# A change to a kernel

A Trainium2 kernel in raw Bass. Each change is traced through the code before it is run; then its result is given, and at the end why.

## The inputs

From the reference program:

~~~python
kernel_name = 'mk_gnn_resnorm_d4_gnn_r16_9bc49c'
~~~

The reference program's inputs, by name, type and shape:

~~~text
x: float32 [3125, 128]
src: int32 [50000]
dst: int32 [50000]
edge_attr_128: float32 [50000, 128]
edge_weight: float32 [50000]
L0_gnn_W1: float32 [128, 128]
L0_gnn_b1: float32 [128]
L0_gnn_W2: float32 [128, 128]
L0_gnn_b2: float32 [128]
L0_gnn_W3: float32 [128, 128]
L0_gnn_b3: float32 [128]
L1_gnn_weight_l: float32 [128, 128]
L1_gnn_weight_r: float32 [128, 128]
L1_gnn_att: float32 [1, 4, 32]
L1_gnn_bias: float32 [128]
L2_gnn_W_f: float32 [384, 128]
L2_gnn_b_f: float32 [128]
L2_gnn_W_s: float32 [384, 128]
L2_gnn_b_s: float32 [128]
L3_gnn_conv_W: float32 [10, 128, 128]
L3_gnn_conv_b: float32 [10, 128]
L3_gnn_ln_g: float32 [10, 128]
L3_gnn_ln_b: float32 [10, 128]
L3_gnn_res_W: float32 [128, 128]
L3_gnn_res_b: float32 [128]
L3_gnn_res_g: float32 [128]
L3_gnn_res_beta: float32 [128]
~~~

## The kernel

This version passes the check below. Parts that the changes do not touch are left out, as marked.

~~~python
import numpy as np
import concourse.bass as bass
from concourse import mybir
F32 = mybir.dt.float32
I32 = mybir.dt.int32
BF16 = mybir.dt.bfloat16
F32R = mybir.dt.float32r
ALU = mybir.AluOpType
ACT = mybir.ActivationFunctionType
AX = mybir.AxisListType
N = 3125
E = 50000
# ... lines 13 to 96 left out
        before = c["h_t"][0:ER, 2 * EC:3 * EC].bitcast(I32)
# ... lines 98 to 603 left out
KP = NU + NS - 1
KP += -KP % 32
NPB = KP // PQ
# ... lines 607 to 620 left out
        self.after = sb("pairs_up_to_tile", [NS - 1, 1])
# ... lines 622 to 1368 left out
def attention(nc, c, d, att, rows, acc, meanwhile):
    from contextlib import ExitStack
    with ExitStack() as ctx:
# ... lines 1372 to 1425 left out
        LATE, AHEAD = NPB + 2 - BEHIND, 2
# ... lines 1427 to 1429 left out
        def _(pool):
            for b in range(NPB):
# ... lines 1432 to 1436 left out
            for b in range(NPB - HOLD, NPB):
# ... lines 1438 to 1443 left out
        def _(sp):
            with nc.allow_non_contiguous_dma(reason="one value to a partition"):
                sp.dma_start(att_c[:, :], att.rearrange("o h f -> (h f) o")).then_inc(s_in, 16)
            for b in range(NPB):
# ... lines 1448 to 1460 left out
            for b in range(NPB - 4, NPB):
# ... lines 1462 to 1465 left out
        def _(pe):
# ... lines 1467 to 1531 left out
            for i in range(NPB + BEHIND + 1):
# ... lines 1533 to 1536 left out
                if 2 <= i <= NPB + 1:
# ... lines 1538 to 1544 left out
                if 1 <= i < NPB:
                    keep_busy(i - 1)
                if i < NPB:
                    terms(i)
        @block.scalar
        def _(act):
# ... lines 1551 to 1601 left out
            for i in range(NPB + BEHIND):
# ... lines 1603 to 1608 left out
                if 1 <= i <= NPB:
# ... lines 1610 to 1614 left out
                if 0 <= i - BEHIND + AHEAD < NPB:
# ... lines 1616 to 1618 left out
        def _(dve):
# ... lines 1620 to 1692 left out
            def merge(b):
                tile = four(nc, dve, c["pair_tile"], b, NS - 1)
                s = b // PER_SB
                dve.wait_ge(s_A, b + 1)
                carries = b % PER_SB == 0 and b
                if carries:
                    dve.wait_ge(s_sl, s + 1)
                    dve.wait_ge(s_O, PQ * b)
                    for w in range(2):
                        heads = acc[:, w, bass.ds(tile[0], 1), :].rearrange("r o (h f) -> r (o h) f", h=HEADS)
                        vec.tensor_tensor(heads, heads, scale[:, :].unsqueeze(2).to_broadcast([T, HEADS, HW]), ALU.mult).then_inc(s_rs, 1)
                for q in range(PQ):
                    k = b * PQ + q
                    dve.wait_ge(s_O, k - 1) if k >= 2 else dve.wait_ge(s_cl, 1)
                    if carries and q < 2:
                        dve.wait_ge(s_rs, 2 * s)
                    o = acc[:, q % 2, bass.ds(tile[q], 1), :].rearrange("r o f -> r (o f)")
                    vec.tensor_tensor(o, o, sums(b)[0:T, q // 2, (q % 2) * SW:(q % 2 + 1) * SW], ALU.add).then_inc(s_O, 1)
            onehots_t(0)
            for i in range(NPB + BEHIND + 1):
                if BEHIND <= i < NPB + BEHIND:
                    message(i - BEHIND)
                if 1 <= i <= NPB:
# ... lines 1716 to 1720 left out
                if i + 1 < NPB:
# ... lines 1722 to 1726 left out
                if i > BEHIND:
                    merge(i - BEHIND - 1)
# ... lines 1729 to 1745 left out
def bridge_and_gate(nc, c, d, br, acc, rows, ea, w_f, w_s, ly, room):
    from contextlib import ExitStack
    with ExitStack() as ctx:
# ... lines 1749 to 1792 left out
        names = ("weights_loaded", "weights_negated", "sums_cleared", "onehot", "onehot_t", "edge_t", "edge_t_copied",
                 "core_sum", "core_sum_read", "core_abs", "core_exp", "log", "softplus", "gate", "messages", "pair_sums", "node_sums", "columns_summed",
# ... lines 1795 to 1809 left out
        def _(pool):
# ... lines 1811 to 1814 left out
            for b in range(NPB):
# ... lines 1816 to 1820 left out
            for b in range(NPB - 4, NPB):
                pool.wait_ge(s_g[b % 4], 16 * PQ * (b // 4 + 1))
        @block.sync
        def _(sp):
# ... lines 1825 to 1841 left out
            for b in range(4, NPB):
# ... lines 1843 to 1846 left out
            for b in range(NPB - 4, NPB):
# ... lines 1848 to 1850 left out
        def _(pe):
# ... lines 1852 to 1938 left out
            for b in range(NPB):
                if b + 2 < NPB:
                    transposes(b + 2)
                if b + 1 < NPB:
# ... lines 1943 to 1945 left out
            scatter(NPB - 1)
        @block.scalar
        def _(act):
# ... lines 1949 to 1992 left out
            for b in range(NPB):
# ... lines 1994 to 1997 left out
                if b + 2 < NPB:
# ... lines 1999 to 2005 left out
            gate(NPB - 1)
        @block.vector
        def _(dve):
# ... lines 2009 to 2046 left out
                dve.wait_ge(s_p1, g + 1)
                vec.tensor_tensor(rows[:, 2, s0:s0 + n, :], full[:, g % 3, 0:n, :], rows[:, 1, s0:s0 + n, :], ALU.subtract).then_inc(s_p2, 1)
            def copy_places(b):
                n = min(3, NPB - b) * PQ
                if b:
                    dve.wait_ge(s_oh, b)
                vec.tensor_copy(places[:, 0:n], c["pair_dst"][:, b * PQ:b * PQ + n]).then_inc(s_pl, 1)
            def onehots(b):
                dve.wait_ge(s_dr[b % 4], 16 * (b // 4 + 1))
                if b >= 2:
                    dve.wait_ge(s_z, b - 1)
                vec.tensor_scalar(oht[:, b % 2, :], dr[0:T, b % 4, :], c["lane"][0:T, 0:1], None, ALU.is_equal).then_inc(s_oht, 1)
                if b >= 4:
                    dve.wait_ge(s_A, b - 3)
                dve.wait_ge(s_pl, b // 3 + 1)
                place = places[:, b % 3 * PQ:(b % 3 + 1) * PQ]
                vec.tensor_tensor(oh[:, b % 4, :, :], c["ramp"][:, 0:T].unsqueeze(1).to_broadcast([128, PQ, T]),
                                  place.unsqueeze(2).to_broadcast([128, PQ, T]), ALU.is_equal).then_inc(s_oh, 1)
            def add(b):
                dve.wait_ge(s_z, b + 1)
                dve.wait_ge(s_g[b % 4], 16 * PQ * (b // 4 + 1))
                if b >= 2:
                    dve.wait_ge(s_sp, b - 1)
                vec.tensor_tensor(z[:, b % 2, :, :], core_of(b), xj[:, b % 4, :, :], ALU.add).then_inc(s_zr, 1)
            def softplus(b):
                dve.wait_ge(s_ln, b + 1)
                if b >= 1:
                    dve.wait_ge(s_msg, b)
                vec.scalar_tensor_tensor(sp_[:, :, :], z[:, b % 2, :, :], 0.0, core_of(b), ALU.max, ALU.add).then_inc(s_sp, 1)
            def message(b):
                dve.wait_ge(s_gt, b + 1)
                dve.wait_ge(s_oh, b + 1)
                if b >= 2:
                    dve.wait_ge(s_A, b - 1)
                vec.tensor_tensor(msg[:, b % 2, :, :], gate_of(b), sp_[:, :, D:W], ALU.mult).then_inc(s_msg, 1)
            def merge(b):
                node = four(nc, dve, c["pair_node"], b, N - T)
                dve.wait_ge(s_A, b + 1)
                for q in range(PQ):
                    k = b * PQ + q
                    dve.wait_ge(s_O, k - 1) if k >= 2 else dve.wait_ge(s_cl, 1)
                    o = (odd if q % 2 else c["h_t"])[:, bass.ds(node[q], T)]
                    vec.tensor_tensor(o, o, p_a[:, q * T:(q + 1) * T], ALU.add).then_inc(s_O, 1)
            def fold(b):
                for j, (c0, n) in enumerate(SPANS):
                    if DONE[j] == b:
                        dve.wait_ge(s_O, PQ * (b + 1))
                        cols = slice(c0, c0 + n)
                        vec.tensor_tensor(c["h_t"][:, cols], c["h_t"][:, cols], odd[:, cols], ALU.add).then_inc(s_fin, 1)
                        dve.wait_ge(s_fin, j + 1)
            normed(0)
            normed(1)
            for i in range(NG_ + 3):
                if there(i):
                    added(i)
                if there(i + 2):
                    normed(i + 2)
                if i == 0:
                    dve.wait_ge(br.s_w, br.LOADS)
                    vec.tensor_scalar(br.w[:, :, 0:D], br.w[:, :, 0:D], -1.0, None, ALU.mult).then_inc(br.s_n, 1)
                    vec.tensor_scalar(br.bias[:, 0:D], br.bias[:, 0:D], -1.0, None, ALU.mult).then_inc(br.s_n, 1)
                if i == 3:
                    dve.wait_ge(br.s_n, 2)
                if there(i - 3):
                    biased(i - 3)
                if there(i - 1):
                    scaled(i - 1)
                if i == 3:
                    dve.wait_ge(s_w, 32)
                    vec.tensor_scalar(we[:, 0:D], we[:, 0:D], -1.0, None, ALU.mult).then_inc(s_wn, 1)
                if i == 7:
                    copy_places(0)
                if i in (7, 8):
                    onehots(i - 7)
            for g in range(NG_ + 1):
                if there(g):
                    rest(g)
                if there(g - 1):
                    third_part(g - 1)
            add(0)
# ... lines 2127 to 2146 stand in the diff
            fold(NPB - 1)
def graph_network(nc, a, out):
    from contextlib import ExitStack
    c = shared_tensors(nc)
    c["sems"].begin(c)
    d = dram_scratch(nc)
    c["adj_stored"] = [c["sems"].take(f"adjacency_columns_stored_{k}") for k in range(2)]
    c["dinv_loaded"], c["dinv_stored"] = c["sems"].take("dinv_loaded"), c["sems"].take("dinv_stored")
    L = a["L3_gnn_conv_W"].shape[0]
    deep = {n: [a["L3_gnn_" + n][l] for l in range(L)] for n in ("conv_W", "conv_b", "ln_g", "ln_b")}
    layers, middle = ExitStack(), ExitStack()
    lz = Layers(nc, c, layers, "deep", deep["conv_W"] + [a["L3_gnn_res_W"]], [deep["conv_b"] + [a["L3_gnn_res_b"]], deep["ln_g"] + [a["L3_gnn_res_g"]],
                                                                              deep["ln_b"] + [a["L3_gnn_res_beta"]]], True)
    near = middle.enter_context(nc.sbuf_tensor("near_room", [128, PARTS * NS * D // 2], F32))
    rows = near[0:T, :].bitcast(BF16).rearrange("r (p s f) -> r p s f", p=PARTS, s=NS)
    with ExitStack() as held:
        sb, _ = scope(nc, held)
        columns = sb("adjacency_columns", [128, 2, NS, BW])
        c["dinv_rows"] = sb("dinv_rows", [NS, T])
        ly = Layers(nc, c, held, "gcn", [a[f"L0_gnn_W{i}"] for i in (1, 2, 3)], [[a[f"L0_gnn_b{i}"] for i in (1, 2, 3)]], False, columns)
        with ExitStack() as ctx:
            sb, _ = scope(nc, ctx)
            c["degree_parts"] = sb("degree_parts", [NS, NSP * BW])
            c["lane_words"] = sb("lane_words", [128, 4, 128 * GC])
            c["extra_bounds"] = sb("extra_bounds", [1, NSP + 1], I32)
            c["extra_cells"] = sb("extra_cells", [128, UO])
            c["extra_column"] = sb("extra_column", [1, UO], I32)
            c["extra_first"] = sb("extra_first", [1, UO], I32)
            c["extra_edge_step"] = sb("extra_edge_step", [128, GC])
            c["group_begun"] = sb("group_begun", [128, GC, UO])
            c["group_steps"] = sb("group_steps", [128, GC, 128])
            edge_lanes(nc, c, d, a["src"], a["dst"], a["edge_weight"], a["x"], columns)
            build_adjacency(nc, c, d, columns, ly)
        path = EdgePath(nc, c, d, held, a["src"], a["dst"], near)
        norm = NormTail(nc, c, held, "norm0", c["x_t"], path.work)
        gcn_layers(nc, c, d, ly, norm, path=path, tables=TablesTail(nc, c, d, held, norm, (a["L1_gnn_weight_l"], a["L1_gnn_weight_r"]), rows, near, path))
    c["sems"].end()
    wf, ws = a["L2_gnn_W_f"], a["L2_gnn_W_s"]
    with middle:
        sb, _ = scope(nc, middle)
        wide = sb("wide_room", [128, 2 * NS * HEADS * (HF + 1)])
        acc = wide[0:T, :].rearrange("r (w s f) -> r w s f", w=2, s=NS)
        br = Bridge(nc, c, middle)
        attention(nc, c, d, a["L1_gnn_att"], rows, acc,
                  lambda sp: br.load(sp, nc, wf, ws, a["L2_gnn_b_f"], a["L2_gnn_b_s"], a["L1_gnn_bias"]))
        target = sb("gate_target_rows", [T, PARTS, NS, 2 * D], BF16)
        lz.take_weights()
        bridge_and_gate(nc, c, d, br, acc, target, a["edge_attr_128"], wf, ws, lz, (near, wide))
    c["sems"].end()
    with layers as ctx:
        lz.make_ring(nc, ctx)
        branch = Residual(nc, c, ctx, L)
        gcn_layers(nc, c, d, lz, None, branch=branch, nodes=NodesNorm(nc, c, ctx, branch.sum, out), head=NormHead(nc, c, "norm2"))
_INS = ['x', 'src', 'dst', 'edge_attr_128', 'edge_weight', 'L0_gnn_W1', 'L0_gnn_b1', 'L0_gnn_W2', 'L0_gnn_b2', 'L0_gnn_W3', 'L0_gnn_b3',
        'L1_gnn_weight_l', 'L1_gnn_weight_r', 'L1_gnn_att', 'L1_gnn_bias', 'L2_gnn_W_f', 'L2_gnn_b_f', 'L2_gnn_W_s', 'L2_gnn_b_s',
        'L3_gnn_conv_W', 'L3_gnn_conv_b', 'L3_gnn_ln_g', 'L3_gnn_ln_b', 'L3_gnn_res_W', 'L3_gnn_res_b', 'L3_gnn_res_g', 'L3_gnn_res_beta']
def kernel(**inputs):
    import numpy as _np
    import concourse.bacc as _bacc
    from concourse import mybir as _mybir
    from concourse.bass_utils import run_bass_kernel_spmd as _run
    nc = _bacc.Bacc("TRN2", target_bir_lowering=False, num_devices=1)
    arrays, args = {}, {}
    for name in _INS:
        a = _np.ascontiguousarray(inputs[name])
        if name == 'edge_attr_128':
            rows = _np.zeros((E + EB, D), a.dtype)
            rows[:E] = a
            a = rows
        arrays[f"in_{name}_dram"] = a
        args[name] = nc.dram_tensor(f"in_{name}_dram", a.shape, _mybir.dt.from_np(a.dtype), kind="ExternalInput").ap()
    out = nc.dram_tensor("out_dram", (N, D), F32, kind="ExternalOutput").ap()
    graph_network(nc, args, out)
    r = _run(nc, [arrays], core_ids=[0])
    return r.results[0]["out_dram"]
~~~

## The check

Each version is built for the chip and then run in the instruction-level simulator with its race detector on. The run must end, and the outputs must be finite and agree with the reference within bounds. A version can fail by a data race, a semaphore race, a deadlock, NaN or inf, wrong values, a read of memory that it has not written, or a refusal by the build. The simulator fills memory that was never written with NaN and refuses most reads of bytes that still belong to an earlier tile.

## Change 1, to the kernel above

~~~diff
--- before.py
+++ after.py
@@ -2127,20 +2127,19 @@
             for b in range(NPB):
                 if b >= 1:
                     softplus(b - 1)
+                if b >= 2:
+                    merge(b - 2)
+                    fold(b - 2)
+                if b % 3 == 1 and b + 2 < NPB:
+                    copy_places(b + 2)
                 if b + 2 < NPB:
                     onehots(b + 2)
                 if b >= 1:
                     message(b - 1)
                 if b + 1 < NPB:
                     add(b + 1)
-                else:
-                    softplus(b)
-                if b >= 1:
-                    merge(b - 1)
-                if 1 <= b < NPB - 1:
-                    fold(b - 1)
-                if b % 3 == 0 and b + 3 < NPB:
-                    copy_places(b + 3)
+            softplus(NPB - 1)
+            merge(NPB - 2)
             message(NPB - 1)
             fold(NPB - 2)
             merge(NPB - 1)
~~~

### Trace

1. The diff, hunk by hunk, all in the vector engine's main loop of `bridge_and_gate`.
 - Added after `softplus(b - 1)`: `if b >= 2: merge(b - 2); fold(b - 2)`. These touch PSUM `p_a`, SBUF `odd` and `c["h_t"]`, and semaphores s_A, s_O, s_cl, s_fin.
 - Added before `onehots`: `if b % 3 == 1 and b + 2 < NPB: copy_places(b + 2)`. It touches `places`, s_oh, s_pl.
 - Removed: `else: softplus(b)`, `merge(b - 1)`, the guarded `fold(b - 1)`, and `copy_places(b + 3)` at `b % 3 == 0`.
 - Added after the loop: `softplus(NPB - 1)` and `merge(NPB - 2)`, ahead of the unchanged tail.

2. Coverage by hand. Old merges in the loop: b-1 for b = 1..NPB-1, giving 0..NPB-2. New: b-2 for b = 2..NPB-1, giving 0..NPB-3, then `merge(NPB - 2)`; `merge(NPB - 1)` stays in the tail. Old folds in the loop: 0..NPB-3. New folds: 0..NPB-3. Both tails then fold NPB-2 and NPB-1. Old `copy_places` arguments: 3, 6, 9, ... below NPB, from trips 0, 3, 6. New: 3, 6, 9, ... below NPB, from trips 1, 4, 7. Every call occurs once, in the same order within its own kind, so s_O, s_fin, s_pl, s_sp and s_msg reach the same totals with the same numbering.

3. What actually moves, as one linear stream.
 - Old around the boundary of trips b-1 and b: `add(b)`, `merge(b-2)`, `fold(b-2)`, possibly `copy_places(b+2)`, `softplus(b-1)`, `onehots(b+2)`, `message(b-1)`.
 - New: `add(b)`, `softplus(b-1)`, `merge(b-2)`, `fold(b-2)`, possibly `copy_places(b+2)`, `onehots(b+2)`, `message(b-1)`.
 - Old end: `message(NPB-2)`, `softplus(NPB-1)`, `merge(NPB-2)`, `message(NPB-1)`, `fold(NPB-2)`, `merge(NPB-1)`. The new end is identical.
 So the whole change amounts to moving `softplus(b-1)` ahead of the merge, fold and copy that used to precede it.

4. First trips. Trip 0: `onehots(2)`, `add(1)`. Trip 1: `softplus(0)`, `copy_places(3)`, `onehots(3)`, `message(0)`, `add(2)`. Is `places` overwritten while still read? `copy_places(3)` holds `dve.wait_ge(s_oh, b)`, so s_oh >= 3, and `onehots(0..2)` are complete; onehots 2 was issued in trip 0, so the wait can be met. `onehots(3)` then holds `dve.wait_ge(s_pl, b // 3 + 1)`, s_pl >= 2, which that copy gives. A middle trip, b = 4: `copy_places(6)` needs s_oh >= 6, onehots 5 having been issued in trip 3; `onehots(6)` needs s_pl >= 3, the third copy. Closed for both hazards.

5. Can the earlier `softplus(b-1)` wait on something that needs `merge(b-2)`? Its waits are `s_ln >= b` and `s_msg >= b-1`. The latter is `message(b-2)`, issued in trip b-1. The former is the scalar engine's log for b-1, fed by `add(b-1)` of trip b-2. `merge(b-2)` raises s_O to PQ*(b-1). The natural waiter is the scatter of block b-1, because `p_a[:, q * T:(q + 1) * T]` has no slot index for b. That scatter also needs `msg` of b-1, and `message(b-1)` comes after `softplus(b-1)` in both versions. Nothing behind that scatter on the tensor queue could therefore have been a prerequisite of `softplus(b-1)` in the passing version. The scalar and tensor waits themselves are left out, but no cycle follows from the printed ones.

6. Can `merge(b-2)` itself starve? It needs s_A >= b-1, the scatter of b-2. That scatter needs `message(b-2)` of trip b-1 and `merge(b-3)` of trip b-1, both earlier. At trip 2, `merge(0)` needs s_A >= 1, from `message(0)` of trip 1. At trip NPB-1, `merge(NPB-3)` needs s_A >= NPB-2, from `message(NPB-3)` of trip NPB-2. `message(b-1)` afterwards needs only s_A >= b-2 and `onehots(b+2)` only s_A >= b-1, both implied by the merge just passed. Closed.

7. Buffers of `softplus(b-1)`. It writes `sp_`, a single buffer; the previous reader `message(b-2)` is covered by the s_msg wait. It reads `z[:, (b-1) % 2]`, and `add(b)` just ahead writes `z[:, b % 2]`, the other half. The next writer of its half is `add(b+1)`, which holds s_sp >= b. None of `sp_`, `z` and `core_of` is named in `merge`, `fold` or `copy_places`, so the exchanged instructions share no named operand.

8. `message(b-1)` reads `sp_` without a wait on s_sp. Did the moved merge or copy supply that order before? No: in the old order they came before the softplus. The Trainium skill's Vector engine page warns that the pipeline drain does not make a same-engine read-after-write safe, so a wait is needed. The printed candidate is `dve.wait_ge(s_gt, b + 1)`, with the gate presumably formed from the softplus half; the gate's lines are left out. What matters is that the softplus-to-message stretch gains instructions and loses no wait. The change does not weaken that chain.

9. Accumulation order of `odd` and `c["h_t"]`. Each merge add with k >= 2 holds `dve.wait_ge(s_O, k - 1)`, so add k-2 into the same target has completed. At block boundaries k continues without a gap: the last of `merge(b-3)` is (b-2)*PQ-1 and the first of `merge(b-2)` is (b-2)*PQ. `fold` has its own `s_O >= PQ * (b + 1)` and ends with a wait on s_fin. Nothing relied on the softplus being after these.

10. Lost transitive knowledge. Formerly s_sp = b implied that the vector engine had passed s_A >= b-1. Who could have used that? The writers of what the scatter reads, `oh` and `msg`, hold their own s_A waits, and `merge` holds its own before reading `p_a`. No printed line borrows it.

11. PSUM banks. With the softplus earlier, the scalar engine may work on block b-1's gate while `merge(b-2)` reads `p_a`. The skill's PSUM page says two engines in one bank and quadrant collide even at different addresses. Do gate and `p_a` share a bank? Their allocations are left out, so this cannot be closed by a printed line. `p_a` spans PQ*T values, however, while the core blocks are separate: `add(b)` reads `core_of(b)` before `softplus(b-1)` reads `core_of(b-1)`, so two coexist. Nothing printed places either in `p_a`'s bank. It remains a residual risk.

12. Weighing. Counts and order within each kind are preserved, and the tail is identical. The riskiest new access is the merge's read of `p_a` after the softplus has released the scalar engine; `dve.wait_ge(s_A, b + 1)` closes its data order, leaving only the unseen bank layout. For `places`, `dve.wait_ge(s_oh, b)` closes it. No fault was found, so the forecast is a pass.

Verdict before the run: it passes the check (chance of passing: 90 in 100).

### Result

The version passed the check. It also gave the right result on a Trainium2 chip.

## Why change 1 passed

A near version deadlocked:

~~~text
DeadlockException: Deadlock detected!
simulate(): machine quiescent with 22 timeline(s) still parked — deadlock:
  Core 0: DVE waits for an instruction of its own.
  The program has branches, so an instruction said to be still to come may never run.
  Core 0: DVE is stuck at I-47065 (TensorTensor, kernel.py:2063): gate_places_copied (Sem207) is 1 and must be >= 2. DVE I-47212 (TensorCopy, kernel.py:2053) would add 1, but comes 57 instructions after this wait, on the same engine; 32 more instructions would add to it.
[cut]
~~~

From that version to this one:

~~~diff
--- before.py
+++ after.py
@@ -2131,5 +2131,5 @@
                     merge(b - 2)
                     fold(b - 2)
-                if b % 3 == 1 and 3 < b + 2 < NPB:
+                if b % 3 == 1 and b + 2 < NPB:
                     copy_places(b + 2)
                 if b + 2 < NPB:
~~~

The most fragile part is the single place-buffer refill. `places` holds three blocks, and `onehots(b)` waits `dve.wait_ge(s_pl, b // 3 + 1)`, so `copy_places(3)` must be issued on the vector engine before `onehots(3)`. The new line `if b % 3 == 1 and b + 2 < NPB:` runs at trip 1, just ahead of `onehots(b + 2)` with b + 2 = 3, so s_pl reaches 2 in time. The refill's own wait, s_oh >= 3, is met because `onehots(2)` is issued in trip 0.

The near version's `3 < b + 2` drops exactly that call. Its message fits: `gate_places_copied` is 1 and must be >= 2, and the TensorCopy that would raise it comes 57 instructions later on the same engine. By the loop, that copy is likely `copy_places(6)` of trip 4. An engine stuck on its own later instruction never gets there. The rule comes from the code's waits and the message.

Moving `softplus(b - 1)` ahead of the merge is sound. `merge(b - 2)` keeps `dve.wait_ge(s_A, b + 1)`, its adds keep `dve.wait_ge(s_O, k - 1)`, and the scatter it waits for depends on `message(b - 2)`, issued in trip b-1.

The trace in hindsight. The forecast was right. Step 4 decided it: it counted s_pl >= 2 for `onehots(3)` and found the copy in trip 1, the very call whose absence deadlocked the near version. Step 2 had already shown that arguments 3, 6, 9 all survive. Step 5 on the scalar and tensor queues, step 8 on the gate and step 11 on banks rested on left-out lines. The simulator pass settles steps 5 and 8 for the checker, and shows that it reported no bank conflict for step 11. The correct result on a Trainium2 chip supports the same there, for the runs made.

To carry over. When a buffer refill moves to another trip of a software-pipelined loop, list its arguments again and check that the first refill is still issued, on that in-order engine, before the first wait that needs its increment.
